# A change to a kernel

A Trainium2 kernel in raw Bass. Each change is traced through the code before it is run; then its result is given, and at the end why.

## The inputs

From the reference program:

~~~python
kernel_name = 'mk_vit_tower_cls_d4_tok_img1024_r4_e944b1'
~~~

The reference program's inputs, by name, type and shape:

~~~text
x: float32 [8, 256, 256, 1]
cls_tok: float32 [1, 1, 256]
L0_tok_Wa: float32 [1024, 1]
L0_tok_ba: float32 [1]
L0_tok_Wd1: float32 [3072, 3]
L0_tok_bd1: float32 [3]
L0_tok_Wd2: float32 [12288, 3]
L0_tok_bd2: float32 [3]
L0_tok_Wd3: float32 [49152, 3]
L0_tok_bd3: float32 [3]
L0_attn_Wk: float32 [64, 256]
L0_attn_Wv: float32 [64, 256]
L0_attn_Wq: float32 [64, 256]
L0_attn_Wg: float32 [1, 256]
L0_attn_bg: float32 [1]
L0_attn_Wo: float32 [256, 64]
L0_ffn_norm_scale: float32 [256]
L0_ffn_w_router: float32 [8, 256]
L0_ffn_w_up: float32 [8, 1024, 256]
L0_ffn_w_down: float32 [8, 256, 512]
L1_attn_Wq_down: float32 [256, 1024]
L1_attn_Wk_down: float32 [256, 1024]
L1_attn_Wv_down: float32 [256, 1024]
L1_attn_Wq_up_c: float32 [64, 8]
L1_attn_Wq_up_e: float32 [64, 8]
L1_attn_Wk_up_c: float32 [64, 8]
L1_attn_Wk_up_e: float32 [64, 8]
L1_attn_Wv_up: float32 [64, 16]
L1_attn_Wc: float32 [256, 256]
L1_ffn_w_router: float32 [16, 256]
L1_ffn_gate_up_proj: float32 [16, 256, 1024]
L1_ffn_down_proj: float32 [16, 512, 256]
L1_ffn_w_gate: float32 [512, 256]
L1_ffn_w_up: float32 [512, 256]
L1_ffn_w_down: float32 [256, 512]
L2_attn_Win_f: float32 [1024, 256]
L2_attn_convw_f: float32 [512, 4]
L2_attn_convb_f: float32 [512]
L2_attn_Wx_f: float32 [80, 512]
L2_attn_Wdt_f: float32 [512, 16]
L2_attn_bdt_f: float32 [512]
L2_attn_Alog_f: float32 [512, 32]
L2_attn_Dp_f: float32 [512]
L2_attn_Wout_f: float32 [256, 512]
L2_attn_ln_g_f: float32 [256]
L2_attn_ln_b_f: float32 [256]
L2_attn_Win_b: float32 [1024, 256]
L2_attn_convw_b: float32 [512, 4]
L2_attn_convb_b: float32 [512]
L2_attn_Wx_b: float32 [80, 512]
L2_attn_Wdt_b: float32 [512, 16]
L2_attn_bdt_b: float32 [512]
L2_attn_Alog_b: float32 [512, 32]
L2_attn_Dp_b: float32 [512]
L2_attn_Wout_b: float32 [256, 512]
L2_attn_ln_g_b: float32 [256]
L2_attn_ln_b_b: float32 [256]
L2_attn_Wfuse: float32 [256, 512]
L2_attn_bfuse: float32 [256]
L2_ffn_gate_w: float32 [8, 256]
L2_ffn_down_w: float32 [8, 64, 256]
L2_ffn_down_b: float32 [8, 64]
L2_ffn_up_w: float32 [8, 256, 64]
L2_ffn_up_b: float32 [8, 256]
L3_attn_W_Q: float32 [256, 256]
L3_attn_W_K: float32 [256, 256]
L3_attn_W_V: float32 [256, 256]
L3_attn_W_K_prime: float32 [256, 256]
L3_attn_W_O: float32 [256, 256]
L3_attn_alpha: float32 []
L3_ffn_router_w: float32 [32, 256]
L3_ffn_router_b: float32 [32]
L3_ffn_weights1: float32 [32, 256, 64]
L3_ffn_bias1: float32 [32, 64]
L3_ffn_weights2: float32 [32, 64, 256]
L3_ffn_bias2: float32 [32, 256]
~~~

## The kernel

This version passes the check below. Parts that the changes do not touch are left out, as marked.

~~~python
from contextlib import ExitStack
import numpy as np
import concourse.bass as bass
from concourse import mybir
F32 = mybir.dt.float32
BF16 = mybir.dt.bfloat16
U32 = mybir.dt.uint32
ALU = mybir.AluOpType
ACT = mybir.ActivationFunctionType
AX = mybir.AxisListType.X
P = 128
B = 8
D = 256
C = D // P
IMG = 256
T = IMG + 1
TP = 3 * P
BANK = 512
# ... lines 19 to 24 left out
def signal(nc, ctx, name):
    return ctx.enter_context(nc.semaphore(name))
class Link:
    def __init__(self, eng, sem):
        self.eng, self.sem, self.i, self.per, self.k, self.done = eng, sem, None, 0, 0, 0
    def __call__(self, ins):
        ins.then_inc(self.sem, 1)
        self.k += 1
        at = self.done + self.k
# ... lines 34 to 69 left out
def section_tokens(nc, k, img, wa, wd, tok_b):
    rows = [IMG >> l for l in range(4)]
# ... lines 72 to 74 left out
    with ExitStack() as ctx:
        sb = lambda name, shape: ctx.enter_context(nc.sbuf_tensor("tok_" + name, shape, F32))
# ... lines 77 to 85 left out
        bias = sb("bias", [P, 10])
        part = sb("part", [P, 20])
        lg = sb("lg", [P, 20])
# ... lines 89 to 97 left out
        with nc.Block() as block:
# ... lines 99 to 122 left out
            def _(dve):
# ... lines 124 to 150 left out
                for j, l in enumerate((3, 2, 1)):
                    n = 3 * cols[l] * rows[l]
                    for bb in range(BB):
                        for s in range(3):
                            at = j * 6 + bb * 3 + s
# ... lines 156 to 181 left out
                for bb in range(BB):
                    nc.vector.tensor_scalar_mul(low[3][:, bb], low[3][:, bb], ex[:, 18 + bb:19 + bb])
                    for j, l in enumerate((3, 2, 1)):
                        for s in range(3):
                            at = j * 6 + bb * 3 + s
# ... lines 187 to 209 left out
def layer_norm(nc, k, block, after=None):
    sq, rstd, ps = [k.ln_sq, k.ln_cen], k.ln_rstd, k.ln_ps
    def tensor(pe):
        def mean(i):
            if i:
                pe.wait_ge(k.ln_cent, i)
            for c in range(C):
                ins = nc.tensor.matmul(ps[:, 0, 0:T], k.mean[:], k.h[:, c, i:i + 1, :], start=(c == 0), stop=(c == C - 1))
            ins.then_inc(k.ln_mean, 1)
        def variance(i):
            pe.wait_ge(k.ln_sqd, i + 1)
            if i:
                pe.wait_ge(k.ln_log, i)
            for c in range(C):
                ins = nc.tensor.matmul(ps[:, 1, 0:T], k.mean[:], sq[i % 2][:, c, :], start=(c == 0), stop=(c == C - 1))
            ins.then_inc(k.ln_var, 1)
# ... lines 226 to 230 left out
    def scalar(act):
        act.preload_act_table_set("natural_log_exp_and_others")
        def square(i):
            act.wait_ge(k.ln_cent, i + 1)
            if i >= 2:
                act.wait_ge(k.ln_var, i - 1)
            nc.scalar.activation(sq[i % 2][:], k.x[:, :, i, :], ACT.Square).then_inc(k.ln_sqd, 1)
        def root(i):
            act.wait_ge(k.ln_var, i + 1)
            if i:
                act.wait_ge(k.ln_free, i + 1)
            nc.scalar.activation(rstd[:], ps[:, 1, 0:T], ACT.Ln, bias=k.eps[:, 0:1]).then_inc(k.ln_log, 1)
            act.wait_ge(k.ln_log, i + 1)
            nc.scalar.activation(rstd[:], rstd[:], ACT.Exp, scale=-0.5).then_inc(k.ln_std, 1)
# ... lines 245 to 249 left out
    def vector(dve):
        def center(i):
            dve.wait_ge(k.ln_mean, i + 1)
            nc.vector.tensor_tensor(k.x[:, :, i, :], k.h[:, :, i, :], ps[:, 0, 0:T].unsqueeze(1).broadcast_to([P, C, T]), ALU.subtract).then_inc(k.ln_cent, 1)
        def normalize(i):
            dve.wait_ge(k.ln_std, i + 1)
            nc.vector.tensor_tensor(k.x[:, :, i, :], k.x[:, :, i, :], rstd[:].unsqueeze(1).broadcast_to([P, C, T]), ALU.mult).then_inc(k.ln_free, 1)
# ... lines 257 to 263 left out
def section_memory(nc, k, wqv, wk, wg, bg, wo):
    M = 64
    SC = 1.0 / (M ** 0.5) / (T ** 0.5)
    with ExitStack() as ctx:
        sb = lambda name, shape: ctx.enter_context(nc.sbuf_tensor("mem_" + name, shape, F32))
        ps = lambda name, shape: ctx.enter_context(nc.psum_tensor("mem_" + name, shape, F32))
# ... lines 270 to 285 left out
        ln_tensor, ln_scalar, ln_vector = layer_norm(nc, k, None)
        with nc.Block() as block:
# ... lines 288 to 351 left out
            def _(dve):
# ... lines 353 to 362 left out
                with dve.Fori(0, B) as i:
# ... lines 364 to 385 left out
                    hb = k.h[:, :, bass.ds(i, 1), :].rearrange("p c o t -> p c (o t)")
# ... lines 387 to 391 left out
RING, NB, NE = 3, 6, 4
# ... lines 393 to 431 left out
def section_attention(nc, k, tag, causal, scale, con, w_q, w_k, w_v, w_o, fold=None, rope=None, w_k2=None, alpha=None):
    A = 2 if w_k2 is not None else 1
# ... lines 434 to 436 left out
    with ExitStack() as ctx:
        sb = lambda name, shape, dt=F32: ctx.enter_context(nc.sbuf_tensor(tag + "_" + name, shape, dt))
        ps = lambda name, shape: ctx.enter_context(nc.psum_tensor(tag + "_" + name, shape, F32))
# ... lines 440 to 449 left out
        pl = sb("pl", [HEADS, 2, A, 256])
# ... lines 451 to 466 left out
        free = [signal(nc, ctx, tag + "_free%d" % n) for n in range(RING)]
        ln_tensor, ln_scalar, ln_vector = layer_norm(nc, k, None)
# ... lines 469 to 483 left out
        with nc.Block() as block:
# ... lines 485 to 543 left out
            def _(pe):
# ... lines 545 to 591 left out
                def scores(u, a, jp):
# ... lines 593 to 607 left out
                    for t in range(2):
                        for o in range(2):
                            if row:
                                j = 2 * jp + o
                                r = slice(32 * j, 32 * j + 32)
                                at, w = (t * P, (t + 1) * P) if causal else (t * 256, 256)
                                ins1 = nc.tensor.matmul(dst1[:, o, at:at + w], q[r, b1, t * P:t * P + P], kk[r, b1, a, 0:w], start=not causal, stop=not causal or t == 1)
                        for o in range(2):
                            if col:
                                j = 2 * (1 - jp) + o
                                r = slice(32 * j, 32 * j + 32)
                                at, q0 = (t * 256, t * P) if causal else (t * 256, 0)
# ... lines 620 to 949 left out
DI, NS_, RK, KC = 512, 32, 16, 4
# ... lines 951 to 954 left out
def section_mamba(nc, k, con, dirs, bfuse):
    with ExitStack() as ctx:
        sb = lambda name, shape, dt=F32: ctx.enter_context(nc.sbuf_tensor("ssm_" + name, shape, dt))
        ps = lambda name, shape: ctx.enter_context(nc.psum_tensor("ssm_" + name, shape, F32))
# ... lines 959 to 967 left out
        part = sb("part", [2 * NS_, 2, T], BF16)
# ... lines 969 to 976 left out
        py = ps("py", [P, 2, BANK])
# ... lines 978 to 982 left out
        ln_tensor, ln_scalar, ln_vector = layer_norm(nc, k, None)
# ... lines 984 to 993 left out
            def link(ins):
                n[0] += 1
                assert n[0] <= per
                ins.then_inc(sem, 1)
                eng.wait_ge(sem, i * per + n[0])
            return link
        for d, w in enumerate(dirs):
            n_w = 9 + (d == 0)
            with nc.Block() as block:
# ... lines 1003 to 1070 left out
                def _(pe):
# ... lines 1072 to 1120 left out
                    def mean(i):
                        pe.wait_ge(s["o_out"], i + 1)
                        for c in range(C):
                            ins = nc.tensor.matmul(pm[:, 0, 0:T], k.mean[:], k.ln_sq[:, c, :], start=(c == 0), stop=(c == C - 1))
                        ins.then_inc(s["t_done"], 1)
                    def variance(i):
                        pe.wait_ge(s["sqd"], i + 1)
                        for c in range(C):
                            ins = nc.tensor.matmul(pm[:, 1, 0:T], k.mean[:], k.ln_sq[:, c, :], start=(c == 0), stop=(c == C - 1))
                        ins.then_inc(s["var"], 1)
# ... lines 1131 to 1190 left out
                def _(act):
# ... lines 1192 to 1256 left out
                    def body(i, v, before, after):
                        for n in range(NCH):
# ... lines 1259 to 1267 left out
                            if n < QN:
                                for m in range(NQ_ * n, NQ_ * n + NQ_):
                                    act.wait_ge(s["c_done"], Turn(i, NS_)(m + 1))
                                    nc.scalar.copy(cb[:, m, :], pm[:, m % 2, 0:T]).then_inc(s["c_free"], 1)
# ... lines 1272 to 1289 left out
                def _(dve):
                    if d == 0:
                        ln_vector(dve)
                        dve.wait_ge(k.ln_free, B + 1)
# ... lines 1294 to 1296 left out
                    if d == 0:
                        nc.vector.tensor_copy(sel[:], eye3[:].unsqueeze(2).broadcast_to([3 * NS_, NS_, P])).then_inc(s["sel_set"], 1)
# ... lines 1299 to 1302 left out
                    def split(i, m):
                        r = slice(0, 2 * NS_)
                        dve.wait_ge(s["split_a"], 2 * i + m + 1)
                        nc.vector.tensor_tensor(pm[r, 0, 0:T], pm[r, 0, 0:T], part[:, m, :], ALU.subtract).then_inc(s["split_d"], 1)
# ... lines 1307 to 1311 left out
                    def tail(i, step):
                        if step == 0:
                            dve.wait_ge(s["t_done"], i + 1)
                            nc.vector.tensor_tensor(k.ln_cen[:], k.ln_sq[:], pm[:, 0, 0:T].unsqueeze(1).broadcast_to([P, C, T]), ALU.subtract).then_inc(s["cent"], 1)
                        if step == 1:
                            dve.wait_ge(s["std"], i + 1)
                            nc.vector.tensor_tensor(k.ln_cen[:], k.ln_cen[:], pm[:, 1, 0:T].unsqueeze(1).broadcast_to([P, C, T]), ALU.mult).then_inc(s["scaled"], 1)
                        if step == 2:
                            dve.wait_ge(s["f_done"], i + 1)
                            for c in range(C):
                                hb = k.h[:, c, bass.ds(i, 1), :].rearrange("p o t -> p (o t)")
# ... lines 1323 to 1327 left out
                    def body(i, v, before, after):
                        for n in range(NCH):
# ... lines 1330 to 1333 left out
                            for m in range(4):
                                b2 = pb[:, 2 * (m % 2):2 * (m % 2) + 2, 0:T]
                                dve.wait_ge(s["b_done"], Turn(i, SUB)(4 * n + m + 1))
                                nc.vector.tensor_tensor(b2, b2, dtu2[:, v, j:j + 1, :].broadcast_to([P, 2, T]), ALU.mult).then_inc(s["b_set"], 1)
# ... lines 1338 to 1358 left out
def section_adapters(nc, k, w_g, w_d, b_d, w_u, b_u):
    E, BN = 8, 64
    HC = E * BN // P
    with ExitStack() as ctx:
        sb = lambda name, shape, dt=F32: ctx.enter_context(nc.sbuf_tensor("ada_" + name, shape, dt))
        ps = lambda name, shape: ctx.enter_context(nc.psum_tensor("ada_" + name, shape, F32))
# ... lines 1365 to 1370 left out
        lg, ex = sb("lg", [P, E]), sb("ex", [P, E])
# ... lines 1372 to 1374 left out
        bias = sb("bias", [P, C, B])
# ... lines 1376 to 1378 left out
        pl = ps("pl", [P, BANK])
        ph = ps("ph", [P, 2, 2, BANK])
        s = {n: signal(nc, ctx, "ada_" + n) for n in "w_in pooled logits sm_in sm_out ready h_done h_act h_scaled y_done y_free".split()}
        ln_tensor, ln_scalar, ln_vector = layer_norm(nc, k, None)
        with nc.Block() as block:
# ... lines 1384 to 1388 left out
            def _(pe):
                ln_tensor(pe)
                pe.wait_ge(s["w_in"], 16 * 6)
                with pe.Fori(0, B) as i:
# ... lines 1393 to 1395 left out
                    ins.then_inc(s["logits"], 1)
                pe.wait_ge(s["ready"], 1)
                pe.wait_ge(s["y_free"], 1)
                with pe.Fori(0, B) as i:
                    xb = [k.x[:, c, bass.ds(i, 1), :] for c in range(C)]
# ... lines 1401 to 1414 left out
            def _(act):
                ln_scalar(act)
                with act.Fori(0, B) as i:
                    act.wait_ge(s["sm_in"], i + 1)
                    nc.scalar.activation(ex[:], lg[:], ACT.Exp).then_inc(s["sm_out"], 1)
# ... lines 1420 to 1429 left out
            def _(dve):
                ln_vector(dve)
                dve.wait_ge(k.ln_free, B + 1)
# ... lines 1433 to 1438 left out
                with dve.Fori(0, B) as i:
# ... lines 1440 to 1442 left out
                    dve.wait_ge(s["logits"], i + 1)
                    link(nc.vector.tensor_reduce(st[:, 0:1], pl[:, 0:E], AX, ALU.max))
                    nc.vector.tensor_scalar(lg[:], pl[:, 0:E], st[:, 0:1], None, ALU.subtract).then_inc(s["sm_in"], 1)
# ... lines 1446 to 1472 left out
                with dve.Fori(0, B) as i:
                    link.enter(i, 1)
                    dve.wait_ge(s["h_act"], 2 * i + 4)
                    g = gcol[:, bass.ds(i, 1), :].rearrange("p o j -> p j o").broadcast_to([P, HC, T])
                    nc.vector.tensor_tensor(hid[:, 0], hid[:, 0], g, ALU.mult).then_inc(s["h_scaled"], 1)
                    dve.wait_ge(s["y_done"], i + 1)
                    hb = k.h[:, :, bass.ds(i, 1), :].rearrange("p c o t -> p c (o t)")
                    link(nc.vector.tensor_tensor(hb, hb, k.ln_ps[:, :, 0:T], ALU.add))
                    bb = bias[:, :, bass.ds(i, 1)].broadcast_to([P, C, T])
                    nc.vector.tensor_tensor(hb, hb, bb, ALU.add).then_inc(s["y_free"], 1)
                link.leave(B)
        clear(nc, k, s.values())
NTOK = B * T
# ... lines 1486 to 1491 stand in the diff
    glu = top != "one"
    NBLK = (K * NTOK + E * (P - 1)) // P
# ... lines 1494 to 1499 stand in the diff
        ps = lambda name, shape: ctx.enter_context(nc.psum_tensor(tag + "_" + name, shape, F32))
        w_r, rb, sc = sb("wr", [P, C, E]), sb("rb", [P, E]), sb("sc", [P, C])
        iota = sb("iota", [P, 48])
        iorev, k128 = sb("iorev", [P, E]), sb("k128", [P, NCK])
        tri_f, tri = sb("trif", [P, P]), sb("tri", [P, P], BF16)
        oneb = sb("oneb", [P, P], BF16)
        zero, valid = sb("zero", [P, D]), sb("valid", [P, NCK])
        keep = sb("keep", [P, EH, NCK])
        lg, wk = sb("lg", [P, NCK, E]), sb("wk", [P, NCK, E])
        hot = sb("hot", [P, K, NCK, E])
        hotb = sb("hotb", [P, E, NCK], BF16)
        mx, st, gt = sb("mx", [P, 2, NCK]), sb("st", [P, NCK]), sb("gt", [P, 3, NCK])
        inc, pos = sb("inc", [P, E, NCK]), sb("pos", [P, E, NCK])
        cmp_ = sb("cmp", [P, E, NCK])
        nb, binc = sb("nb", [P, E]), sb("binc", [P, E])
# ... lines 1515 to 1521 stand in the diff
            act_g, hid, ht = sb("actg", [P, HID]), sb("hid", [P, 2, HID]), sb("ht", [P, J, P])
        else:
            wt, ht = sb("wt", [P, WR, 2 * 64 + D + 1]), sb("ht", [64 + 1, 2, P])
        yo = sb("yo", [P, YR, D])
        yg, ym = sb("yg", [P, GR, K, D]), sb("ym", [P, 2, D])
        sg, sh = (sb("sg", [P, 2, T]), sb("sh", [P, 2, T])) if shared else (None, None)
        pu = ps("pu", [P, 2, 2, BANK])
        pz = ps("pz", [P, 2, BANK])
# ... lines 1530 to 1536 stand in the diff
        wsem = [signal(nc, ctx, tag + "_w_in%d" % v) for v in range(WR)]
        xsem = [signal(nc, ctx, tag + "_x_in%d" % v) for v in range(XR)]
# ... lines 1539 to 1545 stand in the diff
        per_chunk = lambda ap: ap.unsqueeze(2).broadcast_to([P, NCK, E])
# ... lines 1547 to 1552 stand in the diff
            return pu[:, 0, v, 0:EH * NCK] if EH < E else pz[:, 1, 0:E * NCK]
        with nc.Block() as block:
            @block.sync
            def _(sp):
                sp.dma_start(w_r[:], w_router).then_inc(s["r_in"], 16)
                sp.dma_start(iota[:], k.iota.partition_broadcast(P)).then_inc(s["r_in"], 16)
                sp.dma_start(tri_f[:], k.tri).then_inc(s["r_in"], 16)
                if rms:
                    sp.dma_start(sc[:], scale).then_inc(s["r_in"], 16)
                if top == "one":
                    sp.dma_start(rb[:], b_router.partition_broadcast(P)).then_inc(s["r_in"], 16)
                if shared:
                    sp.dma_start(up[:, WR - 1], w_up[E]).then_inc(s["s_in"], 16)
                    sp.dma_start(down[:, WR - 1], w_down[E]).then_inc(s["s_in"], 16)
                sp.wait_ge(s["zero_set"], 1)
                sp.dma_start(x_dram.rearrange("(r p) d -> p r d", p=P), zero[:].unsqueeze(1).broadcast_to([P, NBLK, D])).then_inc(s["zeroed"], 16)
                def load_weights(b):
                    v = b % WR
                    if b >= WR:
                        sp.wait_ge(s["y_ps"], b - WR + 1)
# ... lines 1573 to 1575 left out
                    if glu:
                        sp.dma_start(up[:, v], w_up[bass.ds(e, 1)].rearrange("o p c f -> p (o c) f")).then_inc(wsem[v], 16)
                        sp.dma_start(down[:, v], w_down[bass.ds(e, 1)].rearrange("o p c f -> p (o c) f")).then_inc(wsem[v], 16)
                    else:
                        sp.dma_start(wt[:, v], w_up[bass.ds(e, 1)].rearrange("o p f -> p (o f)")).then_inc(wsem[v], 16)
                def load_rows(b):
                    if b >= XR:
                        sp.wait_ge(s["xt_ps"], b - XR + 1)
                    sp.dma_start(xr[:, b % XR], x_dram[b * P:b * P + P]).then_inc(xsem[b % XR], 16)
                sp.wait_ge(s["routed"], 1)
                ahead = WR - 1
                for b in range(ahead):
                    load_weights(b)
                sp.wait_ge(scattered, 16 * K * NCK)
                for b in range(ahead):
                    load_rows(b)
                for b in range(ahead, NBLK):
                    load_rows(b)
# ... lines 1594 to 1606 stand in the diff
                    w = chunk_width(m)
                    if m >= GR:
                        pool.wait_ge(s["mixed"], m - GR + 1)
                    for j in range(K):
# ... lines 1611 to 1646 stand in the diff
                        if n >= 2:
                            pe.wait_ge(s["sh_hid"], n - 1)
                        for g in (1, 0):
                            for c in range(C):
                                ins = nc.tensor.matmul(pu[:, j % 2, g, 0:T], up[:, WR - 1, c, g * HID + j * P:g * HID + j * P + P], k.x[:, c, i, :], start=(c == 0), stop=(c == C - 1))
                        ins.then_inc(s["sh_up"], 1)
                    def down_half(j):
# ... lines 1654 to 1657 left out
                        for c in range(C):
                            ins = nc.tensor.matmul(pl[:, c, 0:T], down[:, WR - 1, j, c * P:c * P + P], sh[:, j % 2, :], start=(j == 0), stop=(j == J - 1))
# ... lines 1660 to 1666 left out
                if shared:
                    pe.wait_ge(s["s_in"], 32)
                    pe.wait_ge(s["tok_out"], NCK)
                    for i in range(2):
                        shared_image(i)
                pe.wait_ge(s["hot_in"], 1)
                for v, (lo, hi) in enumerate(halves):
# ... lines 1674 to 1676 left out
                ins.then_inc(s["ranked"], 1)
                if shared:
                    for i in range(2, B):
                        shared_image(i)
                    pe.wait_ge(s["sh_add"], B)
                pe.wait_ge(s["tok_out"], NCK)
# ... lines 1683 to 1707 stand in the diff
                        pe.wait_ge(s["ht_in"], b)
                    for j in range(J):
                        ins = nc.tensor.transpose(pz[:, 0, j * P:j * P + P], hid[:, b % 2, j * P:j * P + P], k.ident[:])
                    ins.then_inc(s["ht_ps"], 1)
                def narrow(b):
                    pe.wait_ge(s["ht_in"] if glu else s["hid_in"], b + 1)
                    if b:
                        pe.wait_ge(s["y_in"], b)
                    if glu:
                        for j in range(J):
                            ins = nc.tensor.matmul(pl[:, 1, 0:D], ht[:, j, :], down[:, b % WR, j, :], start=(j == 0), stop=(j == J - 1))
# ... lines 1719 to 1732 stand in the diff
                for m in range(NCK):
                    w = chunk_width(m)
                    if K == 2:
                        pe.wait_ge(s["mixed"], m + 1)
# ... lines 1737 to 1740 left out
                    if m >= 2:
                        pe.wait_ge(s["combined"], m - 1)
                    for c in range(C):
                        ins = nc.tensor.transpose(pl[:, m % 2, c * P:c * P + w], src[:, c * P:c * P + P], k.ident[0:w, 0:w])
# ... lines 1745 to 1767 stand in the diff
                if top == "sigmoid1":
                    act.wait_ge(s["gate_set"], 1)
# ... lines 1770 to 1776 stand in the diff
                if shared:
                    for n in range(B * J):
                        act.wait_ge(s["sh_up"], n + 1)
                        if n >= 2:
                            act.wait_ge(s["sh_hid"], n - 1)
                        nc.scalar.activation(sg[:, n % 2, :], pu[:, n % 2, 1, 0:T], ACT.Silu).then_inc(s["sh_act"], 1)
# ... lines 1783 to 1790 stand in the diff
                        if b:
                            act.wait_ge(s["hid_in"], b)
                        nc.scalar.activation(act_g[:], pu[:, b % 2, 1, :], ACT.Silu).then_inc(s["g_act"], 1)
                    else:
                        act.wait_ge(s["up_done"], b + 1)
                        if b >= 2:
                            act.wait_ge(s["y_ps"], b - 1)
                        nc.scalar.activation(ht[0:64, b % 2, :], pu[0:64, b % 2, 0, 0:P], ACT.Relu, bias=wt[0:64, b % WR, 128 + D:129 + D]).then_inc(s["hid_in"], 1)
                def take_result(b):
                    act.wait_ge(s["y_ps"], b + 1)
                    if b >= YR:
                        act.wait_ge(ysem[b % YR], 16 * (b // YR))
# ... lines 1803 to 1813 stand in the diff
            @block.vector
            def _(dve):
                link = Link(dve, k.dve_link)
                nc.vector.memset(zero[:], 0.0).then_inc(s["zero_set"], 1)
# ... lines 1818 to 1820 left out
                link(nc.vector.memset(lg[:, NCK - 1, :], 0.0))
                nc.vector.memset(keep[:, :, 0:1], 0.0)
                nc.vector.memset(valid[:, NCK - 1:NCK], 0.0)
                if not glu:
                    nc.vector.memset(ht[64:65, :, :], 1.0)
                dve.wait_ge(s["r_in"], 16 * n_r)
                nc.vector.tensor_copy(tri[:], tri_f[:])
# ... lines 1828 to 1852 stand in the diff
                    link(nc.vector.tensor_tensor(wk[:], wk[:], per_expert(iorev[:]), ALU.mult))
                    link(nc.vector.tensor_reduce(st[:], wk[:], AX, ALU.max))
                    link(nc.vector.tensor_tensor(hot[:, j], per_expert(iorev[:]), per_chunk(st[:]), ALU.is_equal))
                    if j + 1 < K:
                        link(nc.vector.scalar_tensor_tensor(out=lg[:], in0=hot[:, j], scalar=NEG, in1=lg[:], op0=ALU.mult, op1=ALU.add))
                if K == 2:
                    nc.vector.tensor_tensor(gt[:, 2, :], mx[:, 1, :], mx[:, 0, :], ALU.subtract).then_inc(s["gate_in"], 1)
                    link(nc.vector.tensor_tensor(wk[:], hot[:, 0], hot[:, 1], ALU.add))
                    nc.vector.tensor_tensor(turned_view(hotb[:]), wk[:], per_chunk(valid[:]), ALU.mult).then_inc(s["hot_in"], 1)
                else:
                    if glu:
                        nc.vector.tensor_scalar(gt[:, 2, :], mx[:, 0, :], -1.0, None, ALU.mult).then_inc(s["gate_in"], 1)
                    nc.vector.tensor_tensor(turned_view(hotb[:]), hot[:, 0], per_chunk(valid[:]), ALU.mult).then_inc(s["hot_in"], 1)
                if glu:
                    dve.wait_ge(s["exp_in"], 1)
# ... lines 1868 to 1872 left out
                    else:
                        ins.then_inc(s["gate_set"], 1)
                def shared_hidden(n):
                    dve.wait_ge(s["sh_act"], n + 1)
                    nc.vector.tensor_tensor(sh[:, n % 2, :], pu[:, n % 2, 0, 0:T], sg[:, n % 2, :], ALU.mult).then_inc(s["sh_hid"], 1)
                def shared_add(i):
                    dve.wait_ge(s["sh_out"], i + 1)
                    nc.vector.tensor_tensor(k.h[:, :, i, :], k.h[:, :, i, :], pl[:, :, 0:T], ALU.add).then_inc(s["sh_add"], 1)
# ... lines 1881 to 1887 left out
                dve.wait_ge(s["ranked"], 1)
# ... lines 1889 to 1906 left out
                nc.vector.tensor_copy(slot[:, 0:K, :], slot_f[:, 0:K, :]).then_inc(s["routed"], 1)
# ... lines 1908 to 1910 left out
                def multiply(b):
                    dve.wait_ge(s["g_act"], b + 1)
                    dve.wait_ge(s["up_done"], 2 * b + 2)
                    if b >= 2:
                        dve.wait_ge(s["ht_ps"], b - 1)
                    nc.vector.tensor_tensor(hid[:, b % 2, :], pu[:, b % 2, 0, :], act_g[:], ALU.mult).then_inc(s["hid_in"], 1)
                def take_hidden(b):
                    dve.wait_ge(s["ht_ps"], b + 1)
# ... lines 1919 to 1924 stand in the diff
                            take_hidden(b - 1)
                        if b < NBLK:
                            multiply(b)
                for m in range(NCK):
                    w = chunk_width(m)
                    if K == 2:
                        dve.wait_ge(gsem[m % GR], 32 * (m // GR + 1))
                        if m >= 2:
                            dve.wait_ge(s["ym_ps"], m - 1)
                        y = yg[0:w, m % GR]
                        link(nc.vector.tensor_scalar(ym[0:w, m % 2, :], y[:, 0, :], gt[0:w, 0, m:m + 1], None, ALU.mult))
                        nc.vector.scalar_tensor_tensor(out=ym[0:w, m % 2, :], in0=y[:, 1, :], scalar=gt[0:w, 1, m:m + 1], in1=ym[0:w, m % 2, :], op0=ALU.mult, op1=ALU.add).then_inc(s["mixed"], 1)
# ... lines 1937 to 1939 left out
                    src = pl[:, m % 2, 0:C * P].rearrange("p (c t) -> p c t", c=C)[:, :, 0:w]
                    dst = hf[:, :, m * P:m * P + w]
                    nc.vector.tensor_tensor(dst, dst, src, ALU.add).then_inc(s["combined"], 1)
                dve.wait_ge(s["combined"], NCK)
        clear(nc, k, [*s.values(), *wsem, *xsem, *ysem])
def build(nc, a, out, last):
    with ExitStack() as ctx:
        sb = lambda name, shape, dt=F32: ctx.enter_context(nc.sbuf_tensor(name, shape, dt))
# ... lines 1948 to 1956 left out
        k.xb = sb("xb", [P, C, TP])
        k.cls = sb("cls", [P, C])
        k.ones = sb("ones", [P, TP])
        k.mean = sb("mean", [P, P])
        k.ident = sb("ident", [P, P])
        k.eps = sb("eps", [P, 2])
        k.junk = sb("junk", [P, P])
        k.ln_cen, k.ln_sq, k.ln_rstd = sb("ln_cen", [P, C, T]), sb("ln_sq", [P, C, T]), sb("ln_rstd", [P, T])
        k.ln_ps = ctx.enter_context(nc.psum_tensor("ln_ps", [P, 2, BANK], F32))
# ... lines 1966 to 1993 left out
def kmajor(w):
    K, M = w.shape
    return np.ascontiguousarray(w.reshape(K // P, P, M).transpose(1, 0, 2))
def kmajors(w):
    E, K, M = w.shape
# ... lines 1999 to 2003 left out
def pad_cols(w):
    K = w.shape[0]
# ... lines 2006 to 2028 left out
def layouts(i):
# ... lines 2030 to 2056 left out
    turned = np.arange(8) ^ 1
# ... lines 2058 to 2107 left out
~~~

## The check

Each version is built for the chip and then run in the instruction-level simulator with its race detector on. The run must end, and the outputs must be finite and agree with the reference within bounds. A version can fail by a data race, a semaphore race, a deadlock, NaN or inf, wrong values, a read of memory that it has not written, or a refusal by the build. The simulator fills memory that was never written with NaN and refuses most reads of bytes that still belong to an earlier tile.

## Change 1, to the kernel above

~~~diff
--- before.py
+++ after.py
@@ -1486,6 +1486,10 @@
 NCK = -(-NTOK // P)
 def chunk_width(m):
     return min(P, NTOK - m * P)
+NTOK = B * T
+NCK = -(-NTOK // P)
+def chunk_width(m):
+    return min(P, NTOK - m * P)
 def section_sparse(nc, k, tag, E, top, w_router, w_up, w_down, b_router=None, scale=None, shared=False):
     K = 2 if top == "softmax2" else 1
     rms = top == "softmax2"
@@ -1494,6 +1498,7 @@
     HID = 512
     J = HID // P
     WR, XR, YR, GR = (3, 4, 3, 4) if glu else (6, 6, 4, 4)
+    XB = 1 if glu else 2
     EH = E // 2 if E > 16 else E
     with ExitStack() as ctx:
         sb = lambda name, shape, dt=F32: ctx.enter_context(nc.sbuf_tensor(tag + "_" + name, shape, dt))
@@ -1515,7 +1520,11 @@
         slot_f, slot = sb("slotf", [P, 2, NCK]), sb("slot", [P, 2, NCK], U32)
         ebc = sb("ebc", [1, NBLK, E])
         eb_f, eb = sb("ebf", [1, NBLK]), sb("eb", [1, NBLK], mybir.dt.int32)
-        tok = sb("tok", [P, NCK, D])
+        rw = sb("rw", [P, C, E + P])
+        tok = sb("tok", [P, NCK, 2 * E + D])
+        rstd = sb("rstd", [P, 2, 1 + rms, T])
+        if rms:
+            xn, eps2 = sb("xn", [P, 2, C, T]), sb("eps2", [P, 1])
         xr, xt = sb("xr", [P, XR, D]), sb("xt", [P, 2, C, P])
         if glu:
             up, down = sb("up", [P, WR, C, 2 * HID]), sb("down", [P, WR, J, D])
@@ -1530,7 +1539,7 @@
         pl = k.ln_ps
         x_dram = nc.dram_tensor(tag + "_x_dram", [NBLK * P, D], F32).ap()
         y_dram = nc.dram_tensor(tag + "_y_dram", [NBLK * P, D], F32).ap()
-        names = ("r_in s_in zero_set zeroed const_set rms_sq rms_ms rms_log rms_std rms_x turned tok_out logits hot_in ranked gate_in exp_in gate_set "
+        names = ("r_in s_in zero_set zeroed rw_set mean cent sqd var log std free xn_set skipped turned tok_out hot_in ranked gate_in exp_in gate_set "
                  "tok_set routed xt_ps xt_in up_done g_act hid_in ht_ps ht_in y_ps y_in mixed ym_ps combined "
                  "sh_up sh_act sh_hid sh_out sh_add").split()
         s = {n: signal(nc, ctx, tag + "_" + n) for n in names}
@@ -1539,7 +1548,9 @@
         ysem = [signal(nc, ctx, tag + "_y_out%d" % v) for v in range(YR)]
         scattered = signal(nc, k.ctx, tag + "_scattered")
         gsem = [signal(nc, k.ctx, tag + "_g_in%d" % v) for v in range(GR)]
-        ln_tensor, ln_scalar, ln_vector = layer_norm(nc, k, None)
+        sq = [k.ln_sq, k.ln_cen]
+        rows = slice(E, E + D)
+        chunks_of = [[m for m in range(NCK) if (m * P + chunk_width(m) - 1) // T == i] for i in range(B)]
         n_r = 3 + (1 if rms else 0) + (1 if top == "one" else 0)
         flat = lambda ap: ap.rearrange("p c b t -> p c (b t)")
         xf, hf = flat(k.x[:]), flat(k.h[:])
@@ -1547,6 +1558,8 @@
         per_expert = lambda ap: ap.unsqueeze(1).broadcast_to([P, NCK, E])
         turned_view = lambda ap: ap.rearrange("p e m -> p m e")
         halves = [(0, EH)] + ([(EH, E)] if EH < E else [])
+        def px(b):
+            return pl[:, 0] if glu else pz[:, b % 2]
         def rank_ps(v):
             return pz[:, v, 0:EH * NCK]
         def total_ps(v):
@@ -1594,13 +1607,17 @@
                     load_weights(b)
             @block.gpsimd
             def _(pool):
+                if rms:
+                    for i in range(B):
+                        pool.wait_ge(s["xn_set"], i + 1)
+                        nc.gpsimd.tensor_tensor(k.h[:, :, i, :], k.h[:, :, i, :], xn[:, i % 2], ALU.add).then_inc(s["skipped"], 1)
                 pool.wait_ge(s["zeroed"], 16)
                 pool.wait_ge(s["routed"], 1)
                 for m in range(NCK):
                     w = chunk_width(m)
                     pool.wait_ge(s["tok_set"], m + 1)
                     for j in range(K):
-                        nc.gpsimd.indirect_dma_start(x_dram, bass.IndirectOffsetOnAxis(ap=slot[0:w, j, m:m + 1], axis=0), tok[0:w, m, :], None).then_inc(scattered, 16)
+                        nc.gpsimd.indirect_dma_start(x_dram, bass.IndirectOffsetOnAxis(ap=slot[0:w, j, m:m + 1], axis=0), tok[0:w, m, rows], None).then_inc(scattered, 16)
                 for v in range(YR):
                     pool.wait_ge(ysem[v], 16 * len(range(v, NBLK, YR)))
                 for m in range(NCK):
@@ -1611,36 +1628,40 @@
                         nc.gpsimd.indirect_dma_start(yg[0:w, m % GR, j, :], None, y_dram, bass.IndirectOffsetOnAxis(ap=slot[0:w, j, m:m + 1], axis=0)).then_inc(gsem[m % GR], 16)
             @block.tensor
             def _(pe):
-                ln_tensor(pe)
-                pe.wait_ge(s["r_in"], 16 * n_r)
-                pe.wait_ge(k.ln_free, B + 1)
-                if rms:
-                    for i in range(B):
-                        pe.wait_ge(s["rms_sq"], i + 1)
-                        if i >= 2:
-                            pe.wait_ge(s["rms_log"], i - 1)
+                def mean(i):
+                    if i >= 2:
+                        pe.wait_ge(s["cent"], i - 1)
+                    for c in range(C):
+                        ins = nc.tensor.matmul(pu[:, i % 2, 0, 0:T], k.mean[:], k.h[:, c, i, :], start=(c == 0), stop=(c == C - 1))
+                    ins.then_inc(s["mean"], 1)
+                def variance(i):
+                    pe.wait_ge(s["sqd"], i + 1)
+                    if i >= 2:
+                        pe.wait_ge(s["log"], i - 1)
+                    for c in range(C):
+                        ins = nc.tensor.matmul(pu[:, i % 2, 1, 0:T], k.mean[:], sq[i % 2][:, c, :], start=(c == 0), stop=(c == C - 1))
+                    ins.then_inc(s["var"], 1)
+                def turn_and_route(i):
+                    if i == 0:
+                        pe.wait_ge(s["rw_set"], 1)
+                    for m in chunks_of[i]:
+                        w = chunk_width(m)
+                        at = slice(m * P, m * P + w)
+                        pe.wait_ge(s["free"], i + 1)
+                        if m >= 2:
+                            pe.wait_ge(s["tok_out"], m - 1)
                         for c in range(C):
-                            ins = nc.tensor.matmul(pl[:, i % 2, 0:T], k.mean[:], (k.ln_sq, k.ln_cen)[i % 2][:, c, :], start=(c == 0), stop=(c == C - 1))
-                        ins.then_inc(s["rms_ms"], 1)
-                    pe.wait_ge(s["rms_log"], B)
-                for m in range(NCK):
-                    w = chunk_width(m)
-                    at = slice(m * P, m * P + w)
-                    if rms:
-                        pe.wait_ge(s["rms_x"], min(B - 1, (m * P + w - 1) // T) + 1)
-                    dst = pz[0:w, m // 16, m % 16 * E:m % 16 * E + E]
-                    for c in range(C):
-                        ins = nc.tensor.matmul(dst, xf[:, c, at], w_r[:, c, :], start=(c == 0), stop=(c == C - 1))
-                    if m == NCK - 1:
-                        ins.then_inc(s["logits"], 1)
-                for m in range(NCK):
-                    w = chunk_width(m)
-                    at = slice(m * P, m * P + w)
-                    if m >= 2:
-                        pe.wait_ge(s["tok_out"], m - 1)
-                    for c in range(C):
-                        ins = nc.tensor.transpose(pl[0:w, m % 2, c * P:c * P + P], xf[:, c, at], k.ident[:])
-                    ins.then_inc(s["turned"], 1)
+                            ins = nc.tensor.matmul(pl[0:w, m % 2, c * (E + P):(c + 1) * (E + P)], xf[:, c, at], rw[:, c, :], start=True, stop=True)
+                        ins.then_inc(s["turned"], 1)
+                mean(0)
+                for i in range(B):
+                    if i + 1 < B:
+                        mean(i + 1)
+                    variance(i)
+                    if i >= 2:
+                        turn_and_route(i - 2)
+                turn_and_route(B - 2)
+                turn_and_route(B - 1)
                 def shared_image(i):
                     def up_half(j):
                         n = i * J + j
@@ -1683,25 +1704,23 @@
                 pe.wait_ge(s["routed"], 1)
                 def turn_rows(b):
                     pe.wait_ge(xsem[b % XR], 16 * (b // XR + 1))
-                    if b:
-                        pe.wait_ge(s["xt_in"], b)
+                    if b >= XB:
+                        pe.wait_ge(s["xt_in"], b - XB + 1)
                     for c in range(C):
-                        ins = nc.tensor.transpose(pl[:, 0, c * P:c * P + P], xr[:, b % XR, c * P:c * P + P], k.ident[:])
+                        ins = nc.tensor.transpose(px(b)[:, c * P:c * P + P], xr[:, b % XR, c * P:c * P + P], k.ident[:])
                     ins.then_inc(s["xt_ps"], 1)
-                def widen(b):
-                    pe.wait_ge(s["xt_in"], b + 1)
-                    pe.wait_ge(wsem[b % WR], (32 if glu else 16) * (b // WR + 1))
-                    if b >= 2:
-                        pe.wait_ge(s["hid_in"], b - 1)
-                    if glu:
-                        for g in (1, 0):
-                            for c in range(C):
-                                ins = nc.tensor.matmul(pu[:, b % 2, g, :], xt[:, b % 2, c, :], up[:, b % WR, c, g * HID:g * HID + HID], start=(c == 0), stop=(c == C - 1))
-                            ins.then_inc(s["up_done"], 1)
-                    else:
-                        for c in range(C):
+                def widen(b, g):
+                    if g or not glu:
+                        pe.wait_ge(s["xt_in"], b + 1)
+                        pe.wait_ge(wsem[b % WR], (32 if glu else 16) * (b // WR + 1))
+                        if b >= 2:
+                            pe.wait_ge(s["hid_in"], b - 1)
+                    for c in range(C):
+                        if glu:
+                            ins = nc.tensor.matmul(pu[:, b % 2, g, :], xt[:, b % 2, c, :], up[:, b % WR, c, g * HID:g * HID + HID], start=(c == 0), stop=(c == C - 1))
+                        else:
                             ins = nc.tensor.matmul(pu[0:64, b % 2, 0, 0:P], wt[:, b % WR, c * 64:c * 64 + 64], xt[:, b % 2, c, :], start=(c == 0), stop=(c == C - 1))
-                        ins.then_inc(s["up_done"], 1)
+                    ins.then_inc(s["up_done"], 1)
                 def turn_hidden(b):
                     pe.wait_ge(s["hid_in"], b + 1)
                     if b:
@@ -1719,14 +1738,18 @@
                     else:
                         ins = nc.tensor.matmul(pl[:, 1, 0:D], ht[:, b % 2, :], wt[0:65, b % WR, 128:128 + D], start=True, stop=True)
                     ins.then_inc(s["y_ps"], 1)
-                turn_rows(0)
+                for b in range(XB):
+                    turn_rows(b)
                 for b in range(NBLK + 1):
                     if b < NBLK:
-                        widen(b)
-                    if b and glu:
-                        turn_hidden(b - 1)
-                    if b + 1 < NBLK:
-                        turn_rows(b + 1)
+                        widen(b, 1)
+                    if glu:
+                        if b:
+                            turn_hidden(b - 1)
+                        if b < NBLK:
+                            widen(b, 0)
+                    if b + XB < NBLK:
+                        turn_rows(b + XB)
                     if b:
                         narrow(b - 1)
                 pe.wait_ge(s["y_in"], NBLK)
@@ -1745,23 +1768,35 @@
                     ins.then_inc(s["ym_ps"] if K == 2 else s["mixed"], 1)
             @block.scalar
             def _(act):
-                ln_scalar(act)
-                if rms:
-                    act.wait_ge(k.ln_free, B + 1)
-                    for i in range(B):
-                        if i >= 2:
-                            act.wait_ge(s["rms_ms"], i - 1)
-                        nc.scalar.activation((k.ln_sq, k.ln_cen)[i % 2][:], k.x[:, :, i, :], ACT.Square).then_inc(s["rms_sq"], 1)
-                        act.wait_ge(s["rms_ms"], i + 1)
-                        if i:
-                            act.wait_ge(s["rms_x"], i)
-                        nc.scalar.activation(k.ln_rstd[:], pl[:, i % 2, 0:T], ACT.Ln, bias=k.eps[:, 1:2]).then_inc(s["rms_log"], 1)
-                        act.wait_ge(s["rms_log"], i + 1)
-                        nc.scalar.activation(k.ln_rstd[:], k.ln_rstd[:], ACT.Exp, scale=-0.5).then_inc(s["rms_std"], 1)
-                for m in range(NCK):
-                    w = chunk_width(m)
-                    act.wait_ge(s["turned"], m + 1)
-                    nc.scalar.copy(tok[0:w, m, :], pl[0:w, m % 2, 0:D]).then_inc(s["tok_out"], 1)
+                act.preload_act_table_set("natural_log_exp_and_others")
+                def square(i):
+                    act.wait_ge(s["cent"], i + 1)
+                    if i >= 2:
+                        act.wait_ge(s["var"], i - 1)
+                    nc.scalar.activation(sq[i % 2][:], k.x[:, :, i, :], ACT.Square).then_inc(s["sqd"], 1)
+                def root(i):
+                    act.wait_ge(s["var"], i + 1)
+                    if i >= 2:
+                        act.wait_ge(s["free"], i - 1)
+                    if rms:
+                        nc.scalar.activation(rstd[:, i % 2, 1], pu[:, i % 2, 1, 0:T], ACT.Ln, bias=eps2[:, 0:1], scale=1.0 + 1e-6)
+                    nc.scalar.activation(rstd[:, i % 2, 0], pu[:, i % 2, 1, 0:T], ACT.Ln, bias=k.eps[:, 0:1]).then_inc(s["log"], 1)
+                    act.wait_ge(s["log"], i + 1)
+                    nc.scalar.activation(rstd[:, i % 2], rstd[:, i % 2], ACT.Exp, scale=-0.5).then_inc(s["std"], 1)
+                def take_tokens(i):
+                    for m in chunks_of[i]:
+                        w = chunk_width(m)
+                        act.wait_ge(s["turned"], m + 1)
+                        nc.scalar.copy(tok[0:w, m, :], pl[0:w, m % 2, 0:2 * E + D]).then_inc(s["tok_out"], 1)
+                square(0)
+                for i in range(B):
+                    if i + 1 < B:
+                        square(i + 1)
+                    root(i)
+                    if i >= 2:
+                        take_tokens(i - 2)
+                take_tokens(B - 2)
+                take_tokens(B - 1)
                 if glu:
                     act.wait_ge(s["gate_in"], 1)
                     nc.scalar.activation(gt[:, 2, :], gt[:, 2, :], ACT.Exp).then_inc(s["exp_in"], 1)
@@ -1770,7 +1805,7 @@
                     act.wait_ge(s["tok_out"], NCK)
                     for m in range(NCK):
                         w = chunk_width(m)
-                        nc.scalar.activation(tok[0:w, m, :], tok[0:w, m, :], ACT.Copy, scale=gt[0:w, 0, m:m + 1]).then_inc(s["tok_set"], 1)
+                        nc.scalar.activation(tok[0:w, m, rows], tok[0:w, m, rows], ACT.Copy, scale=gt[0:w, 0, m:m + 1]).then_inc(s["tok_set"], 1)
                 else:
                     act.wait_ge(s["tok_out"], NCK)
                     act.sem_inc(s["tok_set"], NCK)
@@ -1783,8 +1818,8 @@
                 def take_rows(b):
                     act.wait_ge(s["xt_ps"], b + 1)
                     if b >= 2:
-                        act.wait_ge(s["up_done"], (2 if glu else 1) * (b - 1))
-                    nc.scalar.copy(xt[:, b % 2].rearrange("p c t -> p (c t)"), pl[:, 0, 0:D]).then_inc(s["xt_in"], 1)
+                        act.wait_ge(s["up_done"], 2 * (b - 1))
+                    nc.scalar.copy(xt[:, b % 2].rearrange("p c t -> p (c t)"), px(b)[:, 0:D]).then_inc(s["xt_in"], 1)
                 def activate(b):
                     if glu:
                         act.wait_ge(s["up_done"], 2 * b + 1)
@@ -1803,11 +1838,12 @@
                     nc.scalar.activation(yo[:, b % YR, :], pl[:, 1, 0:D], ACT.Copy if glu else ACT.Relu).then_inc(s["y_in"], 1)
                     act.wait_ge(s["y_in"], b + 1)
                     act.dma_start(y_dram[b * P:b * P + P], yo[:, b % YR, :]).then_inc(ysem[b % YR], 16)
-                take_rows(0)
+                if glu:
+                    take_rows(0)
                 for b in range(NBLK + 1):
                     if b < NBLK:
                         activate(b)
-                    if b + 1 < NBLK:
+                    if glu and b + 1 < NBLK:
                         take_rows(b + 1)
                     if b:
                         take_result(b - 1)
@@ -1828,25 +1864,41 @@
                 nc.vector.tensor_scalar(iorev[:], iota[:, 0:E], -1.0, float(E), ALU.mult, ALU.add)
                 link(nc.vector.tensor_scalar(k128[:], iota[:, 0:NCK], float(P), None, ALU.mult))
                 link(nc.vector.memset(valid[0:chunk_width(NCK - 1), NCK - 1:NCK], 1.0))
-                ln_vector(dve)
                 if rms:
-                    dve.wait_ge(k.ln_free, B + 1)
-                    for i in range(B):
-                        hb, xb = k.h[:, :, i, :], k.x[:, :, i, :]
-                        link(nc.vector.tensor_tensor(hb, hb, xb, ALU.add))
-                        dve.wait_ge(s["rms_std"], i + 1)
+                    nc.vector.memset(eps2[:], 1e-11)
+                for c, (at, eye) in enumerate(((0, E), (P, 0))):
+                    nc.vector.tensor_copy(rw[:, c, at:at + E], w_r[:, c, :])
+                    ins = nc.vector.tensor_copy(rw[:, c, eye:eye + P], k.ident[:])
+                ins.then_inc(s["rw_set"], 1)
+                def center(i):
+                    dve.wait_ge(s["mean"], i + 1)
+                    nc.vector.tensor_tensor(k.x[:, :, i, :], k.h[:, :, i, :], pu[:, i % 2, 0, 0:T].unsqueeze(1).broadcast_to([P, C, T]), ALU.subtract).then_inc(s["cent"], 1)
+                def normalize(i):
+                    dve.wait_ge(s["std"], i + 1)
+                    xb = k.x[:, :, i, :]
+                    by = lambda g: rstd[:, i % 2, g].unsqueeze(1).broadcast_to([P, C, T])
+                    if rms:
+                        if i >= 2:
+                            dve.wait_ge(s["skipped"], i - 1)
+                        nc.vector.tensor_tensor(xn[:, i % 2], xb, by(0), ALU.mult).then_inc(s["xn_set"], 1)
+                        dve.wait_ge(s["xn_set"], i + 1)
                         for c in range(C):
-                            ins = nc.vector.scalar_tensor_tensor(out=xb[:, c], in0=xb[:, c], scalar=sc[:, c:c + 1], in1=k.ln_rstd[:], op0=ALU.mult, op1=ALU.mult)
-                        ins.then_inc(s["rms_x"], 1)
-                dve.wait_ge(s["logits"], 1)
+                            ins = nc.vector.scalar_tensor_tensor(out=xb[:, c], in0=xb[:, c], scalar=sc[:, c:c + 1], in1=rstd[:, i % 2, 1], op0=ALU.mult, op1=ALU.mult)
+                    else:
+                        ins = nc.vector.tensor_tensor(xb, xb, by(0), ALU.mult)
+                    ins.then_inc(s["free"], 1)
+                center(0)
+                for i in range(B):
+                    if i + 1 < B:
+                        center(i + 1)
+                    normalize(i)
+                dve.wait_ge(s["tok_out"], NCK)
                 wl = chunk_width(NCK - 1)
-                first = pz[:, 0, 0:16 * E].rearrange("p (m e) -> p m e", e=E)
+                for part in ((slice(0, P), slice(0, NCK - 1)), (slice(0, wl), slice(NCK - 1, NCK))):
+                    ins = nc.vector.tensor_tensor(lg[part], tok[part][:, :, 0:E], tok[part][:, :, E + D:], ALU.add)
+                link(ins)
                 if top == "one":
-                    nc.vector.tensor_tensor(lg[:, 0:16, :], first, rb[:].unsqueeze(1).broadcast_to([P, 16, E]), ALU.add)
-                    link(nc.vector.tensor_tensor(lg[0:wl, 16, :], pz[0:wl, 1, 0:E], rb[0:wl, :], ALU.add))
-                else:
-                    nc.vector.tensor_copy(lg[:, 0:16, :], first)
-                    link(nc.vector.tensor_copy(lg[0:wl, 16, :], pz[0:wl, 1, 0:E]))
+                    link(nc.vector.tensor_tensor(lg[:], lg[:], per_expert(rb[:]), ALU.add))
                 for j in range(K):
                     link(nc.vector.tensor_reduce(mx[:, j, :], lg[:], AX, ALU.max))
                     link(nc.vector.tensor_tensor(wk[:], lg[:], per_chunk(mx[:, j, :]), ALU.is_equal))
@@ -1919,6 +1971,14 @@
                     if b:
                         dve.wait_ge(s["y_ps"], b)
                     nc.vector.tensor_copy(ht[:].rearrange("p j t -> p (j t)"), pz[:, 0, :]).then_inc(s["ht_in"], 1)
+                def take_rows(b):
+                    dve.wait_ge(s["xt_ps"], b + 1)
+                    if b >= 2:
+                        dve.wait_ge(s["up_done"], b - 1)
+                    nc.vector.tensor_copy(xt[:, b % 2].rearrange("p c t -> p (c t)"), px(b)[:, 0:D]).then_inc(s["xt_in"], 1)
+                if not glu:
+                    for b in range(NBLK):
+                        take_rows(b)
                 if glu:
                     for b in range(NBLK + 1):
                         if b:
~~~

### Trace

1. Hunks in order.
   - `NTOK`, `NCK` and `chunk_width` are restated.
   - `XB` is 1 (glu) or 2.
   - SBUF gains `rw`, a wider `tok`, `rstd`, and for rms `xn` and `eps2`.
   - Semaphore names: the six `rms_*`/`logits` go, ten come, `skipped` among them.
   - `layer_norm` gives way to `sq`, `rows` and `chunks_of`. `px(b)` picks `pl[:,0]` or `pz[:,b%2]`.
   - Pool adds `xn` into `k.h`. Scatter reads `tok[..., rows]`.
   - PE gets `mean`, `variance`, `turn_and_route`, a split `widen`, and deeper `turn_rows`.
   - ACT gets `square`, `root`, `take_tokens`. Gate scaling uses `rows`. Non-glu `take_rows` leaves ACT.
   - DVE builds `rw`, runs `center` and `normalize`, sums the logits, and takes non-glu rows.

2. Constants: T=257, NTOK=2056, NCK=17, last chunk 8 tokens. The repeated definitions give the same values. `chunks_of[0]`=[0,1] (last tokens 127, 255), `[1]`=[2,3], `[6]`=[12,13], `[7]`=[14,15,16]. All 17 chunks appear once, in order. Chunk 2 spans images 0 and 1 and waits `free`≥2.

3. Layout of `rw`. c=0: router in 0:E, identity in E:E+128. c=1: identity in 0:128, router in 128:128+E. The outputs start at 0 and E+P, so a `tok` row is logits0, x0, x1, logits1. `rows = slice(E, E + D)` is exactly x, and `tok[...,0:E] + tok[...,E+D:]` is the full logit. At E=32 the pair takes 320 fp32 of a 512-wide bank. Does the second `start=True` damage the first half? The Trainium skill's PSUM page says the flag clears bits and not data, and nothing accumulates here, so both halves stand.

4. Inputs of `rw`: `w_r` arrives under `r_in`, which DVE has already waited for. `rw_set` sits on the last of four copies and DVE is FIFO, so PE's wait covers all. `eps2` is memset before `center(0)` on DVE, and ACT reads it only after `var`, downstream of `cent`.

5. Norm buffers by hand.
   - `mean(2)` overwrites pu(0,0) after `cent`≥1, so center(0) has read it.
   - `variance(2)` waits `log`≥1. That increment is on the second Ln, so both Ln reads of pu(0,1) are over.
   - `square(2)` waits `var`≥1 before rewriting `ln_sq`.
   - `root(2)` waits `free`≥1 before rewriting rstd[0]. At i=7 the same expressions give 6 each, freeing image 5's slots.
   - The Exp over `rstd[:, i % 2]` waits `log`≥i+1, covering both halves.

6. Does the skew deadlock? PE at i=2: mean(3) needs `cent` 2, variance(2) needs `sqd` 3, turn 0 needs `free` 1. DVE gives center(1), center(2), normalize(0) from means 1 to 3. At i=3 chunk 2 needs `tok_out`≥1, which ACT delivers at its i=2 after root(2). ACT's square(3) needs `cent` 4, from mean(3) already issued. The last turns need `free` 7 and 8. It moves.

7. Arithmetic for rms. The layer norm output xc/sqrt(v+1e-5) has mean square v/(v+1e-5). A further RMS with 1e-6 gives xc/sqrt(v(1+1e-6)+1e-11), which is the `scale` and `eps2` pair. `k.eps` is initialised in left-out lines, but the constants are consistent with 1e-5 and 1e-6. The fold is sound on that reading.

8. `normalize`: xn is written from xb, `xn_set` is waited, then xb is rewritten in place, so the earlier reader is done. Slot reuse of xn waits `skipped`≥i-1, that is Pool's add of image i-2. The greatest value ever waited is at i=7: `skipped`≥6, which covers images 0 to 5.

9. Who orders Pool's adds of images 6 and 7 with later users of `k.h`? The semaphore is new, so no unchanged left-out line can wait on it, and the diff has only that one wait. DVE later executes `nc.vector.tensor_tensor(dst, dst, src, ALU.add)` on `hf`. Chunks 12 to 16 fall in images 5 to 7 (image 6 is tokens 1542 to 1798). Increments 7 and 8 are awaited by nobody.

10. Could another chain order them? `free` comes from DVE after `xn_set`, the very increment that starts the Pool add; `tok_out`, `turned` and `routed` descend from it, so none includes the add. Pool itself then goes on to `pool.wait_ge(s["zeroed"], 16)` and the scatters. DVE waits on `gsem`, raised by gathers issued later on Pool's queue. That orders the adds only if a DMA's completion carries completion of earlier unwaited Pool compute. The kernel elsewhere inserts `act.wait_ge(s["y_in"], b + 1)` before its `dma_start`, though that guards a data read. The Trainium skill's GPSIMD page says completion gates whatever waits on the instruction's semaphore and does not hold back the next Pool instruction. No printed line waits for the last two adds, so they stay unordered with DVE's read and write of the same `k.h` bytes. In time the adds would finish long before; only order is missing.

11. Logits on DVE: `tok_out`≥17 is waited. The two parts cover 16 full chunks and 8 rows of the last, and the remaining lg rows keep the memset 0. For "one", `rb` is added after a linked wait. `valid` still masks absent rows.

12. Non-glu rows: turn_rows(0) and (1) use pz banks 0 and 1 after `routed`. turn_rows(2) waits `xt_in`≥1. DVE take_rows(2) waits `up_done`≥1, so xt[0] is free. The last block works alike, and ACT no longer takes rows there, so `xt_in` has one source.

13. Glu: PE b=1 runs widen(1,1) to `up_done` 3, turn_hidden(0) on `hid_in` 1, then widen(1,0) to 4. ACT's `2*b+1`=3 and DVE's `2*b+2`=4 match. take_rows(2) needs `up_done`≥2, held since b=0. turn_rows(2) needs `xt_in`≥2, from ACT's b=0. No cycle, and pu half 0 is protected by the `hid_in`≥b-1 wait done in widen(b,1).

14. Legality and space: Pool touches only SBUF (`k.h`, `xn`). `rw`, `rstd`, `xn` and the wider `tok` add less than 14 KB; the total cannot be formed.

15. Weighing. Pipeline slots, counts, layout and algebra close. What remains is the missing wait for `skipped` 7 and 8 before DVE updates `hf` in the softmax2 form. A race detector that does not fold unwaited Pool compute into a later DMA's completion would flag it. If it does fold that in, the version would pass. The forecast is a data race on `k.h`, with real doubt about that one rule.

Verdict before the run: it fails with a data race (chance of passing: 46 in 100).

### Result

The version failed with a data race.

~~~text
RaceCondition: Single-core race (core 0)
READ(h) without proper synchronization with prior op WRITE(h) which is Pool instruction #24, but this READ is only synchronized with Pool instructions through #23.
Prior Instruction I-1625 :  PL TensorTensor wait:S[moe0_xn_set]>=7 out=[dt.float32@h_set+1542:[[4112, 128], [2056, 2], [1, 257]]] in=[dt.float32@h_set+1542:[[4112, 128], [2056, 2], [1, 257]], dt.float32@moe0_xn_set:[[1028, 128], [1, 514]]] op=AluOpType.add  update:S[moe0_skipped]++1
Current Instruction I-4036 : DVE TensorTensor wait:S[moe0_ym_ps]>=13 out=[dt.float32@h_set+1536:[[4112, 128], [2056, 2], [1, 128]]] in=[dt.float32@h_set+1536:[[4112, 128], [2056, 2], [1, 128]], dt.float32@ln_ps_set:[[1024, 128], [1, 256]]] op=AluOpType.add  update:S[moe0_combined]++1
~~~

## Trying a fix

Step 9 found this fault. Pool #24 is the image 6 add, at token 1542; DVE chunk 12 reads from 1536, synchronized only through #23. A DVE wait for all B `skipped` increments also covers image 7 and, placed after the `tok_out` wait, precedes `shared_add` too.

~~~diff
--- before.py
+++ after.py
@@ -1894,4 +1894,6 @@
                     normalize(i)
                 dve.wait_ge(s["tok_out"], NCK)
+                if rms:
+                    dve.wait_ge(s["skipped"], B)
                 wl = chunk_width(NCK - 1)
                 for part in ((slice(0, P), slice(0, NCK - 1)), (slice(0, wl), slice(NCK - 1, NCK))):
~~~

Pool raises `skipped` once per image, so B is reached exactly after the image 7 add, and every later DVE access to `k.h` follows all eight adds. Pool needs only `xn_set` up to B, which DVE has already issued, so no cycle arises. The `rms` guard keeps the other forms from waiting on a count nobody raises. The remaining risk is a fault in a later section that the first one hid. Chance of passing: 87 in 100.

The patched version passed the check.

The run confirms that waiting for all B `skipped` increments closes the race; the patched version was not run on a chip. The patch cures the fault but orders more than the combining loop needs: Pool's last adds can no longer overlap the logits and routing on DVE. A wait directly before that loop is another place where no `shared_add` runs in the rms form; the callers are left out, so that is only likely.

## Why change 1 failed

The result supplies the deciding rule: a wait on a later Pool gather's `gsem` does not carry the completion of an earlier Pool add that Pool has neither waited for nor drained. A wait that reaches the add's own increment, or a later one ordered behind it, does. Before the change the add ran on DVE under `link`, on the engine that later updates `hf`.

Chip harm is not settled (not run). No guarantee orders the pair, yet the whole routing and expert phase lies between them.

The trace in hindsight. The forecast was right. Steps 8 to 10 decided it, and they hold. The result settles the doubt left in steps 10 and 15. Recounted: image 6 is tokens 1542 to 1798, and `up_done` runs 1, 2, 3, 4. Two steps are loose: step 1 leaves out that `const_set` goes too, so seven names go, and step 6 lists center(2) before normalize(0), while the DVE loop runs normalize(0) first; neither bears on the forecast. Step 7 leaned on left-out `k.eps` lines; the patched version passed with the folded constants. Step 10's "the adds would finish long before" is an estimate that no run shows.

To carry over. When an in-place update moves to another engine, compare the highest semaphore value that any later user of the bytes waits for with the number of increments; slot-reuse waits on two buffers leave the last two updates uncovered unless another chain orders them, and a later DMA from Pool did not cover them for this checker.
